# A change to a kernel

A Trainium2 kernel in raw Bass. Each change is traced through the code before it is run; then its result is given, and at the end why.

## The inputs

The reference program's inputs, by name, type and shape:

~~~text
x: float32 [32, 32, 512]
cond_128: float32 [32, 128]
fside_S_0: float32 [32]
L0_cond_weight: float32 [32, 8, 9]
L0_cond_c_weight: float32 [32, 128]
L0_ffn_router_w: float32 [512, 16]
L0_ffn_router_b: float32 [16]
L0_ffn_router_bias: float32 [16]
L0_ffn_ew1: float32 [16, 512, 128]
L0_ffn_eb1: float32 [16, 128]
L0_ffn_ew2: float32 [16, 512, 128]
L0_ffn_eb2: float32 [16, 128]
L0_ffn_ew3: float32 [16, 128, 512]
L0_ffn_eb3: float32 [16, 512]
L0_ffn_sw1: float32 [512, 256]
L0_ffn_sb1: float32 [256]
L0_ffn_sw2: float32 [512, 256]
L0_ffn_sb2: float32 [256]
L0_ffn_sw3: float32 [256, 512]
L0_ffn_sb3: float32 [512]
L1_cond_W0: float32 [128, 128]
L1_cond_b0: float32 [128]
L1_cond_W1: float32 [128, 128]
L1_cond_b1: float32 [128]
L1_cond_W2: float32 [128, 8]
L1_cond_b2: float32 [8]
L1_cond_weight: float32 [8, 32, 32, 1]
L1_cond_bias_k: float32 [8, 32]
L1_ffn_qweight: int32 [8, 512, 16]
L1_ffn_lut4: float32 [512, 16]
L1_ffn_lut8: float32 [512, 256]
L1_ffn_bias: float32 [512]
~~~

## The kernel

This version passes the check below. Parts that the changes do not touch are left out, as marked.

~~~python
from contextlib import ExitStack
import numpy as np
import concourse.bass as bass
from concourse import mybir
F32 = mybir.dt.float32
BF16 = mybir.dt.bfloat16
F32R = mybir.dt.float32r
I32 = mybir.dt.int32
U8 = mybir.dt.uint8
F8 = mybir.dt.float8e4
ALU = mybir.AluOpType
ACT = mybir.ActivationFunctionType
X = mybir.AxisListType.X
P = 128
N, C, L = 32, 32, 512
T = N * C
TT = T // P
NT = P // C
TAPS, GROUPS = 9, 4
S = 4
NB = L // S
D = 128
E, INTER, TOPK = 16, 128, 2
EG = 4
MC = 2
KE = 8
KT = KE * C // P
ET = TOPK * T // P + E - 1
TILE_LOOPS = (ET - 1) // 4 - 1
O = 512
OI = P // 8
QT = O // OI
G8 = 8
NG = O // G8
BITS_LOOP = (QT - 1) // TILE_LOOPS
BITS_FIRST = QT - BITS_LOOP * TILE_LOOPS
PARTS = 3
HALVES = 2
BLOCK = P // G8
NBLOCK = NG // BLOCK
LT = L // P
BIG = 3.0e38
EST_SQ = 64.0 ** 2 + 2.0 ** -11
SMALL = [("cT", N), ("cwT", C), ("W0", D), ("W1", D), ("W2", KE), ("b0", 1), ("b1", 1), ("sb1", MC), ("sb2", MC),
         ("wk", KT * C), ("rw", S * E), ("convb", C), ("b2", KE), ("bk", C), ("rb", E), ("rbias", E)]
CONST = [("ident", P), ("iota", P), ("rev", E), ("thr", TT), ("tri", E * E), ("blk", NT), ("dmask", C), ("pidx", 1),
         ("tbase", TT), ("ksel", KT * P), ("upper", P), ("mhi", 2 * P), ("mlo", 2 * P), ("mbias", 1), ("ones8", G8)]
def spans(table):
    at, out = 0, {}
    for name, width in table:
        out[name] = slice(at, at + width)
        at += width
    return out, at
SM, SMALL_W = spans(SMALL)
CO, CONST_W = spans(CONST)
def bc(ap, axis, n):
    u = ap.unsqueeze(axis)
    shape = list(u.shape)
    shape[axis] = n
    return u.to_broadcast(shape)
class Region:
    def __init__(self, flat, at=0):
        self.flat, self.at = flat, at
    def __call__(self, shape, dt=F32):
        size = int(np.prod(shape[1:]))
        words = size * mybir.dt.size(dt) // 4
        ap = self.flat[0:shape[0], self.at:self.at + words]
        self.at += words
        assert self.at <= self.flat.shape[1]
        if dt != self.flat.dtype:
            ap = ap.bitcast(dt)
        names = " ".join(f"d{i}" for i in range(len(shape) - 1))
        return ap.rearrange(f"p ({names}) -> p {names}", **{f"d{i}": n for i, n in enumerate(shape[1:])})
def build(nc, A):
    with ExitStack() as ctx:
        def sb(name, shape, dt=F32):
            return ctx.enter_context(nc.sbuf_tensor(name, shape, dt))
        def sem(name):
            return ctx.enter_context(nc.semaphore(name))
        psum = ctx.enter_context(nc.psum_tensor("psum", [P, 8, 512], F32))
        bank = [psum[:, i] for i in range(8)]
        xc_rows = nc.dram_tensor("xc_rows", (T, L), F32, kind="Internal").ap()
        y_slots = nc.dram_tensor("y_slots", (ET * P, L), F32, kind="Internal").ap()
# ... lines 84 to 163 left out
        after_al = Region(ctxrep[:])
        qw = after_al([P, QT, L // 32], I32)
        lut4 = after_al([P, NG, G8])
        bits = Region(x4[:].rearrange("p n b -> p (n b)"))([P, QT, L], U8)
        lut4_parts = Region(diag[:].rearrange("p n c -> p (n c)"))([P, NG, PARTS, G8], BF16)
        bits_now = [Region(sw3[:].rearrange("p m l -> p (m l)"), 4 * P + P * i)([P, L], U8) for i in range(2)]
        match = Region(wconv[:].rearrange("p d m -> p (d m)"))([P, 2, 2, P], BF16)
# ... lines 171 to 266 left out
        s_l8hi = sem("table_rounded")
        s_l8 = sem("table_halves_ready")
        s_place = sem("placing_ones_ready")
        s_now = [sem(f"bits_moved{i}") for i in range(2)]
        s_mh = sem("high_nibbles_matched")
        s_ml = sem("low_nibbles_matched")
        s_hi = sem("high_onehot_ready")
        s_lo = sem("low_onehot_ready")
        s_G = sem("table_rows_summed")
        s_prod = sem("values_chosen")
# ... lines 277 to 301 left out
        def over_tiles(eng, step, last):
            for i in range(4):
                step(0, i)
            with eng.Fori(1, 1 + TILE_LOOPS) as u:
                for i in range(4):
                    step(u, i)
            for k in range(4 * (1 + TILE_LOOPS), last + 1):
                step(k // 4, k % 4)
        block = ctx.enter_context(nc.Block())
        @block.sync
        def _(sp):
# ... lines 313 to 330 left out
            def move_bits(u, par):
                t = 2 * u + par
                if not isinstance(t, int) or t >= 2:
                    sp.wait_ge(s_ml, 2 * t - 2)
                sp.dma_start(bits_now[par], bits[:, bass.ds(t, 1)].rearrange("p a i -> p (a i)")).then_inc(s_now[par], 16)
            def tables(u, par):
                t = 2 * u + par
                sp.wait_ge(s_l8, t - 1)
                sp.dma_start(lut8[par], A["lut8"][bass.ds(t, 1)].rearrange("a p g m -> p (a g) m")).then_inc(s_lut8[par], 16)
            def step(u, i):
                k, kk, par = 4 * u + i, 2 * u + i // 2, i % 2
                if not isinstance(k, int) or k < ET:
                    if not isinstance(k, int) or k >= 2:
                        sp.wait_ge(s_hb, k - 1)
                    e = sp.value_load(expert_of_tile[0:1, bass.ds(k, 1)], min_val=0, max_val=E - 1)
                    sp.dma_start(b12rep[par], A["b12"][bass.ds(e, 1), :].partition_broadcast(P)).then_inc(s_b12[par], 16)
                if not isinstance(k, int) or k >= 2:
                    sp.wait_ge(s_ye, k - 1)
                    sp.dma_start(y_slots[bass.ds((k - 2) * P, P), :], y_sb[par]).then_inc(s_yw[par], 16)
# ... lines 350 to 354 left out
            sp.dma_start(ybias, A["ybias"].partition_broadcast(P)).then_inc(s_ybias, 16)
            with sp.Fori(1, QT // 2) as u:
                for par in range(2):
                    tables(u, par)
# ... lines 359 to 388 left out
            def gather_back(n):
                t, c = n // TOPK, n % TOPK
                nc.gpsimd.indirect_dma_start(yg[n % 4], None, y_slots,
                                             bass.IndirectOffsetOnAxis(slot_i[:, c, t:t + 1], 0)).then_inc(s_back[n % 4], 16)
# ... lines 393 to 405 left out
                        pool.wait_ge(s_comb, n + 1)
                        gather_back(n + 4)
                pool.wait_ge(s_comb, TOPK * (t + 1))
                nc.gpsimd.tensor_tensor(xb[:, t], x_rows[:, t], ybias, ALU.add).then_inc(s_xb, 1)
        @block.scalar
        def _(act):
            act.dma_start(const[:], A["const"]).then_inc(s_const, 16)
            act.wait_ge(s_small, 16)
            act.wait_ge(s_h1, 1)
            nc.scalar.activation(h1T[:], bank[6][:, 0:N], ACT.Gelu, bias=sm["b0"]).then_inc(s_h1T, 1)
            act.wait_ge(s_h2, 1)
            nc.scalar.activation(h2T[:], bank[6][:, 0:N], ACT.Gelu, bias=sm["b1"]).then_inc(s_h2T, 1)
            for h in range(2):
                act.wait_ge(s_ctxrep_mm, h + 1)
                nc.scalar.activation(ctxrep[:, 512 * h:512 * h + 512], bank[4 + 3 * h], ACT.Copy).then_inc(s_ctxrep, 1)
            def stage_rows(t):
                act.wait_ge(s_turn, t + 1)
                if t >= 2:
                    act.wait_ge(s_xcw[t % 2], 16 * (t // 2))
                nc.scalar.activation(xc_stage[:, t % 2], bank[2 + t % 2], ACT.Copy).then_inc(s_stage, 1)
                act.wait_ge(s_stage, t + 1)
                act.dma_start(xc_rows[P * t:P * t + P, :], xc_stage[:, t % 2]).then_inc(s_xcw[t % 2], 16)
            for t in range(4):
                stage_rows(t)
            act.wait_ge(s_attm, 1)
            nc.scalar.activation(att[:], attw[:, 0:KE], ACT.Exp, accum_out=attw[:, KE + 1:KE + 2]).then_inc(s_attex, 1)
            for t in range(4, TT):
                stage_rows(t)
            act.wait_ge(s_attTp, 1)
            nc.scalar.activation(attT[:], bank[6][0:KE, 0:N], ACT.Copy).then_inc(s_attT, 1)
            act.wait_ge(s_rm, 1)
            nc.scalar.activation(ra[:], rbuf[:], ACT.Exp).then_inc(s_rexp, 1)
            def shared_silu(n):
                act.wait_ge(s_sup, n + 1)
                if n >= 2:
                    act.wait_ge(s_hs, n - 1)
                nc.scalar.activation(silu_s[:, n % 2], bank[2 * (n % 2)], ACT.Silu,
                                     bias=sm["sb1"][:, n % MC:n % MC + 1]).then_inc(s_silu, 1)
            shared_silu(0)
            shared_silu(1)
            for h in range(2):
                act.wait_ge(s_agg, h + 2)
                nc.scalar.activation(aggbrep[:, 512 * h:512 * h + 512], bank[6 + h], ACT.Copy).then_inc(s_aggbrep, 1)
            shared_silu(2)
            for h in range(2):
                act.wait_ge(s_gTp, h + 1)
                nc.scalar.activation(gateT[:, 512 * h:512 * h + 512], bank[5 - h][0:E + 1, :], ACT.Copy).then_inc(s_gT, 1)
            shared_silu(3)
            def turned_rows(kk, par):
                k = 2 * kk + par
                act.wait_ge(s_xTp, k + 1)
                if not isinstance(k, int) or k >= 2:
                    act.wait_ge(s_up, k - 1)
                nc.scalar.activation(xgT[par].rearrange("p j t -> p (j t)"), bank[par], ACT.Copy).then_inc(s_xTe, 1)
            def step(u, i):
                k, kk, par = 4 * u + i, 2 * u + i // 2, i % 2
                if not isinstance(k, int) or k + 1 < ET:
                    turned_rows(kk + par, 1 - par)
                if not isinstance(k, int) or k >= 2:
                    act.wait_ge(s_down, k - 1)
                    if not isinstance(k, int) or k >= 4:
                        act.wait_ge(s_yw[par], 16 * (kk - 1))
                    nc.scalar.activation(y_sb[par], bank[5 + par], ACT.Copy).then_inc(s_ye, 1)
                if not isinstance(k, int) or k < ET:
                    act.wait_ge(s_hb, k + 1)
                    if not isinstance(k, int) or k >= 2:
                        act.wait_ge(s_hg, k - 1)
                    nc.scalar.activation(sil[par], h12[par][:, 0:INTER], ACT.Silu).then_inc(s_hsilu, 1)
            act.wait_ge(s_z, TT)
            for t in range(2):
                act.dma_start(lut8[t], A["lut8"][t].rearrange("p g m -> p g m")).then_inc(s_lut8[t], 16)
            turned_rows(0, 0)
            over_tiles(act, step, ET + 1)
            def round_table(u, par):
                act.wait_ge(s_lut8[par], 16 * (u + 1))
                nc.scalar.activation(lut8_halves[par][:, 0], lut8[par], ACT.Copy).then_inc(s_l8hi, 1)
            def step(r, i):
                g = BLOCK * r + i
                act.wait_ge(s_mh, g + 1)
                nc.scalar.activation(hot_hi[i % 2], bank[0], ACT.Relu, bias=co["mbias"]).then_inc(s_hi, 1)
                act.wait_ge(s_ml, g + 1)
                nc.scalar.activation(hot_lo[i % 4], bank[1], ACT.Relu, bias=co["mbias"]).then_inc(s_lo, 1)
                if i % 2 == 0 and (not isinstance(g, int) or 2 <= g < NG - 2):
                    round_table(BLOCK // 4 * r + (i // 2 + 1) // 2, (i // 2 + 1) % 2)
            def copy_rows(r):
                act.wait_ge(s_wblock, r + 1)
                nc.scalar.activation(w_rows[:, bass.ds(r, 1)].rearrange("p a l -> p (a l)"), bank[6],
                                     ACT.Copy).then_inc(s_wrows, 1)
            act.wait_ge(s_up, ET)
            round_table(0, 0)
            round_table(0, 1)
            step(0, 0)
            step(0, 1)
            with act.Fori(0, NBLOCK - 1) as r:
                for i in range(2, BLOCK + 2):
                    step(r, i)
                copy_rows(r)
            for i in range(2, BLOCK):
                step(NBLOCK - 1, i)
            act.wait_ge(s_wlfree, QT + 1)
            nc.scalar.activation(wTl[:, 0], wTl_sum, ACT.Copy).then_inc(s_whi, 1)
            copy_rows(NBLOCK - 1)
            for j in range(LT):
                act.wait_ge(s_wTp, j + 1)
                nc.scalar.activation(wTh[:, 0, j], bank[5 - j], ACT.Copy).then_inc(s_whi, 1)
            def round_input(t):
                act.wait_ge(s_aT, t + 1)
                if t >= 2:
                    act.wait_ge(s_ymm, 2 * t - 2)
                nc.scalar.activation(aT_halves[t % 2][:, 0], aT[t % 2], ACT.Copy).then_inc(s_aThi, 1)
            round_input(0)
            act.wait_ge(s_aT, 1)
            nc.scalar.activation(sq[0].rearrange("p j t -> p (j t)"), aT[0].rearrange("p j t -> p (j t)"),
                                 ACT.Square).then_inc(s_sq, 1)
            for t in range(TT):
                if t + 1 < TT:
                    round_input(t + 1)
                    if t >= 1:
                        act.wait_ge(s_sqsum, t)
                    nc.scalar.activation(sq[(t + 1) % 2].rearrange("p j t -> p (j t)"),
                                         aT[(t + 1) % 2].rearrange("p j t -> p (j t)"), ACT.Square).then_inc(s_sq, 1)
                act.wait_ge(s_ymm, 2 * t + 1)
                if t >= 2:
                    act.wait_ge(s_out[t % 2], 16 * (t // 2))
                nc.scalar.activation(ysel[t % 2], bank[6 + t % 2], ACT.Copy).then_inc(s_ylc, 1)
        @block.vector
        def _(dve):
            chain = [0]
            def link(ins):
                chain[0] += 1
                ins.then_inc(s_v, 1)
                dve.wait_ge(s_v, chain[0])
            v = nc.vector
            dve.wait_ge(s_small, 16)
            dve.wait_ge(s_const, 16)
            dve.wait_ge(s_ctx, 1)
            link(v.tensor_tensor(ctxb[:], bank[5][0:N, 0:C], sm["convb"][0:N], ALU.add))
            v.tensor_tensor(diag[0:N], bc(ctxb[:], 1, N), bc(ident[0:N, 0:N], 2, C), ALU.mult).then_inc(s_diag, 1)
            def conv_out(t):
                dve.wait_ge(s_conv, t + 1)
                if t == 0:
                    dve.wait_ge(s_ctxrep, 2)
                cr = ctxrep[:, P * t:P * t + P].rearrange("p (n c) -> p n c", n=NT)
                v.tensor_tensor(
                    xcT[:, :, P * t:P * t + P].rearrange("p j (n c) -> p n j c", n=NT),
                    bank[t % 2].rearrange("p (n j c) -> p n j c", n=NT, j=S),
                    bc(cr, 2, S), ALU.add).then_inc(s_xcT, 1)
            for t in range(4):
                conv_out(t)
            dve.wait_ge(s_attl, 1)
            link(v.tensor_tensor(attw[:, 0:KE], bank[5][0:N, 0:KE], sm["b2"][0:N], ALU.add))
            link(v.tensor_reduce(attw[:, KE:KE + 1], attw[:, 0:KE], X, ALU.max))
            v.tensor_scalar(attw[:, 0:KE], attw[:, 0:KE], attw[:, KE:KE + 1], None, ALU.subtract).then_inc(s_attm, 1)
            for t in range(4, TT):
                conv_out(t)
            dve.wait_ge(s_attex, 1)
            link(v.reciprocal(attw[:, KE + 2:KE + 3], attw[:, KE + 1:KE + 2]))
            v.tensor_scalar(att[:], att[:], attw[:, KE + 2:KE + 3], None, ALU.mult).then_inc(s_att, 1)
            v.tensor_copy(match[:, 0].rearrange("p a m -> p (a m)"), co["mhi"]).then_inc(s_match, 1)
            v.tensor_copy(match[:, 1].rearrange("p a m -> p (a m)"), co["mlo"]).then_inc(s_match, 1)
            dve.wait_ge(s_logit, 1)
            link(v.tensor_tensor(score[:], bank[4][:, 0:TT * E].rearrange("p (t e) -> p t e", t=TT),
                                 bc(sm["rb"], 1, TT), ALU.add))
            link(v.tensor_reduce(r1[:], score[:], X, ALU.max))
            v.tensor_tensor(rbuf[:], score[:], bc(r1[:], 2, E), ALU.subtract).then_inc(s_rm, 1)
            dve.wait_ge(s_attrep, 2)
# ... lines 572 to 581 left out
            def first_max(out, m, n, a, b):
                link(v.tensor_reduce(r1[:], m, X, ALU.max))
                link(v.tensor_tensor(a, m, bc(r1[:], 2, n), ALU.is_equal))
                link(v.tensor_tensor(b, a, bc(co["rev"][:, 0:n], 1, TT), ALU.mult))
                link(v.tensor_reduce(r2[:], b, X, ALU.max))
                link(v.tensor_tensor(out, b, bc(r2[:], 2, n), ALU.is_equal))
# ... lines 588 to 610 left out
            def shared_hidden(n):
                half, m = n // MC, n % MC
                dve.wait_ge(s_silu, n + 1)
                v.scalar_tensor_tensor(hs[:, m, 512 * half:512 * half + 512], bank[2 * (n % 2) + 1],
                                       sm["sb2"][:, m:m + 1], silu_s[:, n % 2], ALU.add, ALU.mult).then_inc(s_hs, 1)
# ... lines 616 to 624 left out
            link(v.tensor_tensor(ra[:], bank[7][:, 0:TT * E].rearrange("p (t e) -> p t e", t=TT),
                                 bc(tstart[:], 1, TT), ALU.add))
            for c in range(TOPK):
                link(v.tensor_tensor(rc[:], pick[c][:], ra[:], ALU.mult))
                link(v.tensor_reduce(slot_f[:, c], rc[:], X, ALU.add))
            link(v.tensor_copy(slot_i[:], slot_f[:]))
            link(v.tensor_scalar(sq_i[:], slot_i[:], 7, None, ALU.logical_shift_right))
            link(v.tensor_scalar(sr_i[:], slot_i[:], P - 1, None, ALU.bitwise_and))
            link(v.tensor_copy(sq_f[:], sq_i[:]))
            link(v.tensor_copy(sr_f[:], sr_i[:]))
            for c in range(TOPK):
                link(v.tensor_tensor(onehot_r[:, c], bc(co["iota"], 1, TT), bc(sr_f[:, c], 2, P), ALU.is_equal))
                link(v.tensor_tensor(onehot_q[:, c], bc(co["iota"][:, 0:32], 1, TT), bc(sq_f[:, c], 2, 32), ALU.is_equal))
                v.tensor_scalar(tok_p[:, c], onehot_q[:, c], co["pidx"], None, ALU.mult).then_inc(s_hots, 1)
                v.tensor_tensor(tok_t[:, c], onehot_q[:, c], bc(co["tbase"], 2, 32), ALU.mult).then_inc(s_hots, 1)
            link(v.tensor_tensor(eidw[:], bc(tend[:], 1, 32), bc(co["iota"][:, 0:32], 2, E), ALU.is_le))
            link(v.tensor_reduce(eid_f[:], eidw[:], X, ALU.add))
            v.tensor_scalar(expert_of_tile[:], eid_f[:], float(E - 1), None, ALU.min).then_inc(s_route, 1)
            shared_hidden(2)
            shared_hidden(3)
            dve.wait_ge(s_toks, 1)
            v.tensor_copy(tok_of_slot[:], bank[4][:, 0:32]).then_inc(s_route, 1)
            def make_bit(t, tiles, n):
                move = (6 - n % 8, ALU.logical_shift_left) if n % 8 < 7 else (1, ALU.logical_shift_right)
                packed_bytes = qw[:, bass.ds(t, tiles)].rearrange("p t w -> p (t w)").bitcast(U8)
                packed_bytes = packed_bytes.rearrange("p (w b) -> p w b", b=4)
                out = bits[:, bass.ds(t, tiles)].rearrange("p t (w s) -> p (t w) s", s=32)
                ins = v.tensor_scalar(out[:, :, n], packed_bytes[:, :, n // 8], move[0], 0x40, move[1], ALU.bitwise_and)
                if n == 31:
                    ins.then_inc(s_bits, 1)
            def split_lut4(k):
                ins = v.tensor_copy(lut4_parts[:, :, k], lut4)
                if k == PARTS - 1:
                    ins.then_inc(s_l4p, 1)
                else:
                    link(ins)
                    link(v.tensor_tensor(lut4, lut4, lut4_parts[:, :, k], ALU.subtract))
            dve.wait_ge(s_xrows, 16)
            for t in range(TT):
                if t >= 4:
                    dve.wait_ge(s_q, 16)
                    for n in range(8 * (t - 4), 8 * (t - 4) + 8):
                        make_bit(0, BITS_FIRST, n)
                dve.wait_ge(s_z, t + 1)
                v.tensor_tensor(x_rows[:, t], x_rows[:, t], bank[t % 4], ALU.add).then_inc(s_zadd, 1)
            def step(u, i):
                k, kk, par = 4 * u + i, 2 * u + i // 2, i % 2
                if not isinstance(k, int) or k >= 1:
                    dve.wait_ge(s_hTp, k)
                    if not isinstance(k, int) or k >= 3:
                        dve.wait_ge(s_down, k - 2)
                    v.tensor_copy(hidT[1 - par], bank[4][:, 0:P]).then_inc(s_hTe, 1)
                if not isinstance(k, int):
                    for n in range(8 * i, 8 * i + 8):
                        make_bit(BITS_LOOP * u + BITS_FIRST - BITS_LOOP, BITS_LOOP, n)
                elif 1 <= k <= PARTS:
                    dve.wait_ge(s_l4, 16)
                    split_lut4(k - 1)
                if not isinstance(k, int) or k < ET:
                    dve.wait_ge(s_up, k + 1)
                    dve.wait_ge(s_b12[par], 16 * (kk + 1))
                    if not isinstance(k, int) or k >= 2:
                        dve.wait_ge(s_hg, k - 1)
                    v.tensor_tensor(h12[par], bank[2 + par][:, 0:2 * INTER], b12rep[par], ALU.add).then_inc(s_hb, 1)
                    dve.wait_ge(s_hsilu, k + 1)
                    v.tensor_tensor(hid[par], sil[par], h12[par][:, INTER:2 * INTER], ALU.mult).then_inc(s_hg, 1)
            over_tiles(dve, step, ET)
            link(v.tensor_scalar(place, co["pidx"].to_broadcast([P, 2 * P - G8]), 0.0, None, ALU.mult))
            v.tensor_copy(place[:, P - G8:P], co["ones8"]).then_inc(s_place, 1)
            def split_table(t, par):
                dve.wait_ge(s_l8hi, t + 1)
                v.tensor_tensor(lut8_halves[par][:, 1], lut8[par], lut8_halves[par][:, 0].bitcast(F32),
                                ALU.subtract).then_inc(s_l8, 1)
            def copy_weights(t):
                dve.wait_ge(s_wl, t + 1)
                v.tensor_reduce(wTl_sum[:, :, bass.ds(OI * t, OI)].rearrange("p i (g c) -> p i g c", g=2),
                                bank[7][:, 0:LT * 2 * PARTS * G8].rearrange("p (i g k c) -> p i g c k", g=2, k=PARTS, c=G8),
                                X, ALU.add).then_inc(s_wlfree, 1)
            def step(r, i):
                g = BLOCK * r + i
                t = BLOCK // 2 * r + i // 2
                dve.wait_ge(s_G, g + 1)
                dve.wait_ge(s_lo, g + 1)
                v.tensor_tensor(prod[i % 2], bc(hot_lo[i % 4], 1, HALVES), psum[:, 2 + 2 * (i % 2):4 + 2 * (i % 2)],
                                ALU.mult).then_inc(s_prod, 1)
                if i % 2 == 1 and (not isinstance(g, int) or t + 2 < QT):
                    split_table(t + 2, i // 2 % 2)
                if i % 2 == 0 and (not isinstance(g, int) or g >= 1):
                    copy_weights(t - 1)
            v.memset(r1[:], 0.0).then_inc(s_wrows, 1)
            v.memset(r2[:], 0.0).then_inc(s_wlfree, 1)
            split_table(0, 0)
            split_table(1, 1)
            step(0, 0)
            with dve.Fori(0, NBLOCK - 1) as r:
                for i in range(1, BLOCK + 1):
                    step(r, i)
            for i in range(1, BLOCK):
                step(NBLOCK - 1, i)
            copy_weights(QT - 1)
            dve.wait_ge(s_whi, 1)
            dve.wait_ge(s_wlfree, QT + 1)
            v.tensor_tensor(wTl[:, 1], wTl_sum, wTl[:, 0].bitcast(F32), ALU.subtract).then_inc(s_wlo, 1)
            for j in range(LT):
                dve.wait_ge(s_whi, j + 2)
                v.tensor_tensor(wTh[:, 1, j], bank[5 - j], wTh[:, 0, j].bitcast(F32), ALU.subtract).then_inc(s_wlo, 1)
            def linear_in(t):
                dve.wait_ge(s_amm, t + 1)
                if t >= 2:
                    dve.wait_ge(s_aTlo, t - 1)
                    dve.wait_ge(s_sq, t - 1)
                v.tensor_tensor(aT[t % 2], bank[t % 2].rearrange("p (j k) -> p j k", j=LT),
                                bc(aggbrep[:, P * t:P * t + P], 1, LT), ALU.add).then_inc(s_aT, 1)
                dve.wait_ge(s_aThi, t + 1)
                v.tensor_tensor(aT_halves[t % 2][:, 1], aT[t % 2], aT_halves[t % 2][:, 0].bitcast(F32),
                                ALU.subtract).then_inc(s_aTlo, 1)
            def add_squares(t):
                dve.wait_ge(s_sq, t + 1)
                if t >= 2:
                    dve.wait_ge(s_norm, t - 1)
                v.tensor_reduce(sq_sum[t % 2], sq[t % 2].rearrange("p j t -> p t j"), X, ALU.add).then_inc(s_sqsum, 1)
            linear_in(0)
            add_squares(0)
            for t in range(TT):
                dve.wait_ge(s_norm, t + 1)
                v.tensor_scalar(high[t % 2], bank[5][:, 0:1], EST_SQ, None, ALU.is_gt).then_inc(s_high, 1)
                if t + 1 < TT:
                    linear_in(t + 1)
                    add_squares(t + 1)
                dve.wait_ge(s_ylc, t + 1)
                dve.wait_ge(s_ymm, 2 * t + 2)
                dve.wait_ge(s_high, t + 1)
                v.copy_predicated(ysel[t % 2], high[t % 2].to_broadcast([P, L]), bank[3 + t % 2]).then_inc(s_ysel, 1)
                dve.wait_ge(s_ysel, t + 1)
                dve.wait_ge(s_xb, t + 1)
                v.tensor_tensor(ysel[t % 2], ysel[t % 2], xb[:, t], ALU.add).then_inc(s_yout, 1)
        @block.tensor
        def _(pe):
            mm = nc.tensor.matmul
            pe.wait_ge(s_small, 16)
            mm(bank[5][0:N, 0:C], sm["cT"], sm["cwT"], start=True, stop=True).then_inc(s_ctx, 1)
            mm(bank[6][:, 0:N], sm["W0"], sm["cT"], start=True, stop=True).then_inc(s_h1, 1)
            pe.wait_ge(s_h1T, 1)
            mm(bank[6][:, 0:N], sm["W1"], h1T[:], start=True, stop=True).then_inc(s_h2, 1)
            pe.wait_ge(s_ones, 3)
            pe.wait_ge(s_diag, 1)
            for h in range(2):
                mm(bank[4 + 3 * h], ones[0:N, :], diag[0:N, 16 * h:16 * h + 16, :].rearrange("p n c -> p (n c)"),
                   start=True, stop=True).then_inc(s_ctxrep_mm, 1)
            pe.wait_ge(s_wconv, 16)
            def conv(t):
                pe.wait_ge(s_x4[t // 2], 16)
                if t >= 2:
                    pe.wait_ge(s_xcT, t - 1)
                for k in range(NT):
                    for d in range(3):
                        last = mm(bank[t % 2][:, P * k:P * k + P], x4[:, NT * t + k, d:d + NB], wconv[:, d],
                                  start=(d == 0), stop=(d == 2))
                last.then_inc(s_conv, 1)
            def turn(t):
                pe.wait_ge(s_xcT, t + 1)
                if t == 0:
                    pe.wait_ge(s_const, 16)
                    pe.wait_ge(s_ctxrep, 1)
                if t >= 2:
                    pe.wait_ge(s_stage, t - 1)
                for j in range(S):
                    last = nc.tensor.transpose(bank[2 + t % 2][:, P * j:P * j + P], xcT[:, j, P * t:P * t + P], ident)
                last.then_inc(s_turn, 1)
                for j in range(S):
                    last = mm(bank[4][:, E * t:E * t + E], xcT[:, j, P * t:P * t + P], sm["rw"][:, E * j:E * j + E],
                              start=(j == 0), stop=(j == S - 1))
# ... lines 797 to 819 left out
            def shared_down(t):
                pe.wait_ge(s_hs, 2 if t < 4 else 4)
                if t < 4:
                    pe.wait_ge(s_gT, 2)
                else:
                    pe.wait_ge(s_zadd, t - 3)
                for m in range(MC):
                    mm(bank[t % 4], hs[:, m, P * t:P * t + P], sw3[:, m], start=(m == 0), stop=False)
                mm(bank[t % 4], gateT[:, P * t:P * t + P], b3x[:], start=False, stop=True).then_inc(s_z, 1)
# ... lines 829 to 844 left out
                mm(bank[6 + h], ones[0:N, :], diag[0:N, 16 * h:16 * h + 16, :].rearrange("p n c -> p (n c)"),
                   start=True, stop=True).then_inc(s_agg, 1)
            pe.wait_ge(s_sel, 1)
            pe.wait_ge(s_masks, 1)
            pe.wait_ge(s_aggbrep, 2)
            sel = sel_bf[:].rearrange("p t e -> p (t e)")
            mm(bank[7][:, 0:TT * E], upper_bf[:], sel, start=True, stop=False)
            for t in range(1, TT):
                last = mm(bank[7][:, t * E:TT * E], ones_bf[:], sel[:, 0:(TT - t) * E], start=False, stop=(t == TT - 1))
            last.then_inc(s_rank, 1)
            for t in range(TT):
                last = mm(bank[6][:, 0:E], ones_bf[:], sel[:, t * E:t * E + E], start=(t == 0), stop=(t == TT - 1))
            last.then_inc(s_rank, 1)
            shared_up(2)
            pe.wait_ge(s_gate, 1)
            pe.wait_ge(s_bd, 1)
            for h in range(2):
                for t in range(4 * h, 4 * h + 4):
                    last = nc.tensor.transpose(bank[5 - h][0:E + 1, P * (t % 4):P * (t % 4) + P], gate17[:, t], ident)
                last.then_inc(s_gTp, 1)
            shared_up(3)
            pe.wait_ge(s_b3, 16)
            pe.wait_ge(s_hs, 4)
            for t in range(4):
                shared_down(t)
            pe.wait_ge(s_hots, 4)
            n = 0
            for c in range(TOPK):
                for t in range(TT):
                    for part in (tok_p, tok_t):
                        last = mm(bank[4][:, 0:32], onehot_r[:, c, t], part[:, c, t],
                                  start=(n == 0), stop=(n == 2 * TOPK * TT - 1))
                        n += 1
            last.then_inc(s_toks, 1)
            for t in range(4, TT):
                shared_down(t)
            pe.wait_ge(s_w, 16 * E)
            pe.wait_ge(s_zadd, TT)
            pe.wait_ge(s_route, 2)
            def turn_rows(u, i):
                k, par = 4 * u + i, i % 2
                pe.wait_ge(s_gather[i], 16 * (u + 1))
                if not isinstance(k, int) or k >= 2:
                    pe.wait_ge(s_xTe, k - 1)
                for j in range(S):
                    last = nc.tensor.transpose(bank[par][:, P * j:P * j + P], xg[i][:, P * j:P * j + P], ident)
                last.then_inc(s_xTp, 1)
            def expert_of(k):
                return pe.value_load(expert_of_tile[0:1, bass.ds(k, 1)], min_val=0, max_val=E - 1)
            def step(u, i):
                k, kk, par = 4 * u + i, 2 * u + i // 2, i % 2
                if not isinstance(k, int) or k >= 2:
                    e_down = expert_of(k - 2)
                if not isinstance(k, int) or k < ET:
                    e_up = expert_of(k)
                if not isinstance(k, int) or k + 1 < ET:
                    turn_rows(u + (i + 1) // 4, (i + 1) % 4)
                if not isinstance(k, int) or k >= 2:
                    pe.wait_ge(s_hTe, k - 1)
                    if not isinstance(k, int) or k >= 4:
                        pe.wait_ge(s_ye, k - 3)
                    mm(bank[5 + par], hidT[par], w3[:, bass.ds(e_down, 1), :].rearrange("p a l -> p (a l)"),
                       start=True, stop=True).then_inc(s_down, 1)
                if not isinstance(k, int) or 1 <= k <= ET:
                    pe.wait_ge(s_hg, k)
                    nc.tensor.transpose(bank[4][:, 0:P], hid[1 - par], ident).then_inc(s_hTp, 1)
                if not isinstance(k, int) or k < ET:
                    pe.wait_ge(s_xTe, k + 1)
                    if not isinstance(k, int) or k >= 2:
                        pe.wait_ge(s_hb, k - 1)
                    for j in range(S):
                        last = mm(bank[2 + par][:, 0:2 * INTER], xgT[par][:, j],
                                  w12[:, bass.ds(e_up, 1), j, :].rearrange("p a m -> p (a m)"),
                                  start=(j == 0), stop=(j == S - 1))
                    last.then_inc(s_up, 1)
            turn_rows(0, 0)
            over_tiles(pe, step, ET)
            last_down = lambda: step((ET + 1) // 4, (ET + 1) % 4)
            def match_high(j, par):
                mm(bank[0], match[:, 0, par], bits_now[j].bitcast(F8), start=True, stop=True).then_inc(s_mh, 1)
            def match_low(j, par):
                mm(bank[1], match[:, 1, par], bits_now[j].bitcast(F8), start=True, stop=True).then_inc(s_ml, 1)
            def look_up(g, t, i):
                pe.wait_ge(s_hi, g + 1)
                if i % 2 == 0:
                    pe.wait_ge(s_l8, t + 1)
                for h in range(HALVES):
                    last = mm(bank[2 + 2 * (i % 2) + h], lut8_halves[i // 2 % 2][:, h, i % 2], hot_hi[i % 2],
                              start=True, stop=True)
                last.then_inc(s_G, 1)
            def dequantise(r, i):
                g = BLOCK * r + i
                t = BLOCK // 2 * r + i // 2
                more = lambda n: not isinstance(g, int) or g + n < NG
                if more(2) and i % 2 == 0:
                    n = i // 2 + 1
                    pe.wait_ge(s_now[n % 2], 16 * (BLOCK // 4 * r + n // 2 + 1))
                if more(1):
                    look_up(g + 1, BLOCK // 2 * r + (i + 1) // 2, (i + 1) % BLOCK)
                if more(2):
                    match_high((i // 2 + 1) % 2, i % 2)
                pe.wait_ge(s_lo, min(g + 2, NG) if isinstance(g, int) else g + 2)
                if i % 2 == 0:
                    pe.wait_ge(s_wlfree, t + 1)
                for j in range(LT):
                    at = PARTS * G8 * (2 * j + i % 2)
                    last = mm(bank[7][:, at:at + PARTS * G8], hot_lo[i % 4][:, P * j:P * j + P],
                              lut4_parts[:, bass.ds(g, 1)].rearrange("p a k c -> p (a k c)"), start=True, stop=True)
                if i % 2 == 1:
                    last.then_inc(s_wl, 1)
                if more(2):
                    match_low((i // 2 + 1) % 2, i % 2)
                pe.wait_ge(s_prod, g + 1)
                if i == 0:
                    pe.wait_ge(s_wrows, r + 1)
                for h in range(HALVES):
                    last = mm(bank[6], place[:, P - G8 - G8 * i:2 * P - G8 - G8 * i], prod[i % 2][:, h],
                              start=(i == 0 and h == 0), stop=(i == BLOCK - 1 and h == HALVES - 1))
                if i == BLOCK - 1:
                    last.then_inc(s_wblock, 1)
            pe.wait_ge(s_match, 2)
            pe.wait_ge(s_l4p, 1)
            pe.wait_ge(s_now[0], 16)
            match_high(0, 0)
            match_low(0, 0)
            last_down()
            pe.wait_ge(s_hi, 1)
            match_high(0, 1)
            look_up(0, 0, 0)
            pe.wait_ge(s_lo, 1)
            match_low(0, 1)
            pe.wait_ge(s_ye, ET)
            pe.wait_ge(s_place, 1)
            with pe.Fori(0, NBLOCK - 1) as r:
                for i in range(BLOCK):
                    dequantise(r, i)
            for i in range(BLOCK):
                dequantise(NBLOCK - 1, i)
            pe.wait_ge(s_wrows, NBLOCK + 1)
            for j in range(LT):
                for r in range(NBLOCK):
                    last = nc.tensor.transpose(bank[5 - j][:, P * r:P * r + P], w_rows[:, r, P * j:P * j + P], ident)
                last.then_inc(s_wTp, 1)
            def linear_in(t):
                pe.wait_ge(s_comb, TOPK * (t + 1))
                if t >= 2:
                    pe.wait_ge(s_aT, t - 1)
                for j in range(LT):
                    last = mm(bank[t % 2][:, P * j:P * j + P], x_rows[:, t, P * j:P * j + P], bd[:, t], start=True, stop=True)
                last.then_inc(s_amm, 1)
            linear_in(0)
            for t in range(TT):
                if t + 1 < TT:
                    linear_in(t + 1)
                pe.wait_ge(s_aTlo, t + 1)
                if t >= 2:
                    pe.wait_ge(s_ylc, t - 1)
                    pe.wait_ge(s_ysel, t - 1)
                for b, w, ready in ((6, wTl, 1), (3, wTh, 1 + LT)):
                    pe.wait_ge(s_wlo, ready)
                    terms = [(j, ha, hw) for j in range(LT) for ha, hw in ((1, 0), (0, 1), (0, 0))]
                    for n, (j, ha, hw) in enumerate(terms):
                        last = mm(bank[b + t % 2], aT_halves[t % 2][:, ha, j], w[:, hw, j],
                                  start=(n == 0), stop=(n == len(terms) - 1))
                    last.then_inc(s_ymm, 1)
                    if b == 6:
                        pe.wait_ge(s_sqsum, t + 1)
                        if t == 0:
                            pe.wait_ge(s_wlo, 2)
                        else:
                            pe.wait_ge(s_high, t)
                        mm(bank[5][:, 0:1], sq_sum[t % 2], ones[:, 0:1], start=True, stop=True).then_inc(s_norm, 1)
def conv_weights(w):
    out = np.zeros((S, C, 3, S, C), w.dtype)
    pad, per = TAPS // 2, C // GROUPS
    for o in range(C):
        g = o // per
        for j in range(S):
            for k in range(TAPS):
                rel = j + k - pad
                out[rel % S, g * per:(g + 1) * per, rel // S + 1, j, o] = w[o, :, k]
    return out.reshape(P, 3, P)
def packed(table, parts, dtype=np.float32):
    at, width = spans(table)
    out = np.zeros((P, width), dtype)
    for name, a in parts.items():
        a = a.reshape(a.shape[0], -1)
        out[:a.shape[0], at[name].start:at[name].start + a.shape[1]] = a
    return out
def constants():
    p = np.arange(P)
    bits = lambda x, k: x >> k & 1
    match = np.zeros((2, P, 2, P), np.float32)
    for half in range(2):
        for plane in range(4):
            for par in range(2):
                for o in range(G8):
                    row = (4 * half + plane) * OI + par * G8 + o
                    match[half, row, par, 16 * o:16 * o + 16] = np.where(bits(np.arange(16), plane), 0.5, -0.5)
    ksel = np.zeros((KE, KT, KE // KT, C), np.float32)
    for k in range(KE):
        ksel[k, k // (KE // KT), k % (KE // KT)] = 1
    ones = np.array([bin(x).count("1") for x in range(16)])
    return packed(CONST, {
        "ident": np.eye(P), "iota": np.tile(p, (P, 1)), "rev": np.tile(E - np.arange(E), (P, 1)),
        "thr": np.tile(P * np.arange(TT), (P, 1)), "tri": np.tile(np.tri(E, k=-1).reshape(-1), (P, 1)),
        "blk": p[:, None] // C == np.arange(NT), "dmask": p[:, None] % C == np.arange(C), "pidx": p[:, None],
        "tbase": np.tile(P * np.arange(TT), (P, 1)), "ksel": ksel, "upper": p[:, None] < p,
        "mlo": match[0], "mhi": match[1], "mbias": 1 - ones[p % 16][:, None], "ones8": p[:, None] // 16 == np.arange(G8)})
def layout(i):
    a = {k: np.ascontiguousarray(v) for k, v in i.items()}
    rep = lambda v, n=P: np.broadcast_to(v, (n,) + v.shape)
    x4 = np.zeros((S, C, N, NB + 2), a["x"].dtype)
    x4[..., 1:NB + 1] = a["x"].reshape(N, C, NB, S).transpose(3, 1, 0, 2)
# ... lines 1059 to 1061 left out
    q = a["L1_ffn_qweight"]
    lut8 = np.zeros((NG, G8, 16, G8, 16), a["L1_ffn_lut8"].dtype)
    lut4 = np.zeros((G8, 16, NG, G8), a["L1_ffn_lut4"].dtype)
    l8 = a["L1_ffn_lut8"].reshape(NG, G8, 16, 16)
    l4 = a["L1_ffn_lut4"].reshape(NG, G8, 16)
    for o in range(G8):
        lut8[:, o, :, o, :] = l8[:, o]
# ... lines 1069 to 1076 left out
    return {
# ... lines 1078 to 1081 left out
        "b12": np.concatenate([a["L0_ffn_eb1"], a["L0_ffn_eb2"]], -1),
        "q": q.reshape(8, QT, OI, L // 32).transpose(0, 2, 1, 3).reshape(P, QT, L // 32),
        "lut8": lut8.reshape(QT, 2, P, P).transpose(0, 2, 1, 3), "lut4": lut4.reshape(P, NG, G8), "ybias": a["L1_ffn_bias"],
    }
def kernel(**inputs):
# ... lines 1087 to 1090 left out
    for name, a in layout(inputs).items():
        a = np.ascontiguousarray(a)
        arrays[f"in_{name}"] = a
        A[name] = nc.dram_tensor(f"in_{name}", a.shape, mybir.dt.from_np(a.dtype), kind="ExternalInput").ap()
    A["out"] = nc.dram_tensor("out", (T, L), F32, kind="ExternalOutput").ap()
# ... lines 1096 to 1099 left out
~~~

## The check

Each version is built for the chip and then run in the instruction-level simulator with its race detector on. The run must end, and the outputs must be finite and agree with the reference within bounds. A version can fail by a data race, a semaphore race, a deadlock, NaN or inf, wrong values, a read of memory that it has not written, or a refusal by the build. The simulator fills memory that was never written with NaN and refuses most reads of bytes that still belong to an earlier tile.

## Change 1, to the kernel above

~~~diff
--- before.py
+++ after.py
@@ -704,7 +704,6 @@
                 g = BLOCK * r + i
                 t = BLOCK // 2 * r + i // 2
                 dve.wait_ge(s_G, g + 1)
-                dve.wait_ge(s_lo, g + 1)
                 v.tensor_tensor(prod[i % 2], bc(hot_lo[i % 4], 1, HALVES), psum[:, 2 + 2 * (i % 2):4 + 2 * (i % 2)],
                                 ALU.mult).then_inc(s_prod, 1)
                 if i % 2 == 1 and (not isinstance(g, int) or t + 2 < QT):
@@ -924,8 +923,7 @@
                 mm(bank[0], match[:, 0, par], bits_now[j].bitcast(F8), start=True, stop=True).then_inc(s_mh, 1)
             def match_low(j, par):
                 mm(bank[1], match[:, 1, par], bits_now[j].bitcast(F8), start=True, stop=True).then_inc(s_ml, 1)
-            def look_up(g, t, i):
-                pe.wait_ge(s_hi, g + 1)
+            def look_up(t, i):
                 if i % 2 == 0:
                     pe.wait_ge(s_l8, t + 1)
                 for h in range(HALVES):
@@ -936,14 +934,21 @@
                 g = BLOCK * r + i
                 t = BLOCK // 2 * r + i // 2
                 more = lambda n: not isinstance(g, int) or g + n < NG
-                if more(2) and i % 2 == 0:
-                    n = i // 2 + 1
-                    pe.wait_ge(s_now[n % 2], 16 * (BLOCK // 4 * r + n // 2 + 1))
                 if more(1):
-                    look_up(g + 1, BLOCK // 2 * r + (i + 1) // 2, (i + 1) % BLOCK)
+                    pe.wait_ge(s_hi, g + 2)
                 if more(2):
+                    if i % 2 == 0:
+                        n = i // 2 + 1
+                        pe.wait_ge(s_now[n % 2], 16 * (BLOCK // 4 * r + n // 2 + 1))
+                    pe.nop()
                     match_high((i // 2 + 1) % 2, i % 2)
-                pe.wait_ge(s_lo, min(g + 2, NG) if isinstance(g, int) else g + 2)
+                if more(1):
+                    pe.wait_ge(s_lo, g + 2)
+                if more(2):
+                    pe.nop()
+                    match_low((i // 2 + 1) % 2, i % 2)
+                if more(1):
+                    look_up(BLOCK // 2 * r + (i + 1) // 2, (i + 1) % BLOCK)
                 if i % 2 == 0:
                     pe.wait_ge(s_wlfree, t + 1)
                 for j in range(LT):
@@ -952,8 +957,6 @@
                               lut4_parts[:, bass.ds(g, 1)].rearrange("p a k c -> p (a k c)"), start=True, stop=True)
                 if i % 2 == 1:
                     last.then_inc(s_wl, 1)
-                if more(2):
-                    match_low((i // 2 + 1) % 2, i % 2)
                 pe.wait_ge(s_prod, g + 1)
                 if i == 0:
                     pe.wait_ge(s_wrows, r + 1)
@@ -970,9 +973,9 @@
             last_down()
             pe.wait_ge(s_hi, 1)
             match_high(0, 1)
-            look_up(0, 0, 0)
             pe.wait_ge(s_lo, 1)
             match_low(0, 1)
+            look_up(0, 0)
             pe.wait_ge(s_ye, ET)
             pe.wait_ge(s_place, 1)
             with pe.Fori(0, NBLOCK - 1) as r:
~~~

### Trace

1. The diff in order.
 - DVE `step`: drops `dve.wait_ge(s_lo, g + 1)` before the product that reads `hot_lo[i % 4]` and banks 2 to 5.
 - `look_up`: loses parameter `g` and `pe.wait_ge(s_hi, g + 1)`; it still reads `lut8_halves` and `hot_hi`, writes banks 2/3 or 4/5, and increments `s_G`.
 - `dequantise`: the order becomes wait `s_hi`, wait `s_now`, nop, `match_high`, wait `s_lo`, nop, `match_low`, `look_up`, then the bank 7 matmuls. Before, it was `look_up`, `match_high`, wait `s_lo`, bank 7, `match_low`.
 - Prologue: `look_up(0, 0)` moves behind `pe.wait_ge(s_lo, 1)` and `match_low(0, 1)`.

2. Sizes: NG = 64, QT = 32, BLOCK = 16, NBLOCK = 4. At step g, PE now issues match_high(g+2), match_low(g+2), look_up(g+1), bank 7 for g, then the placing matmuls for g. The TensorE page of the Trainium skill states that MATMULs start and complete in program order, so an increment on one matmul covers earlier matmuls but none that come later.

3. Does the DVE product for g still have `hot_lo` for g? It waits for `s_G` to reach g+1, which look_up(g) supplies. For g = 0, `pe.wait_ge(s_lo, 1)` stands before `look_up(0, 0)`. For g = 1, dequantise(0) waits for `s_lo` 2 before look_up(1). For g = 63, dequantise(62) has `more(1)` true and waits for 64. The order passes from ACT through PE to DVE, so the removed wait is covered.

4. Is `hot_hi` ready for look_up(g+1)? `pe.wait_ge(s_hi, g + 2)` stands at the top of the step under the same `more(1)`. For g = 0 the prologue has `pe.wait_ge(s_hi, 1)` before it. All call sites have the new two-argument form. Closed.

5. Are banks 0 and 1 free? match_high(g+2) overwrites what ACT read for g+1; `s_hi` g+2 says that read is complete. match_low(g+2) likewise follows `s_lo` g+2. At g = 62 and 63 neither match is issued. The two nops carry no increment, so no completion is claimed from a sequencer instruction. Closed.

6. Are the banks of look_up(g+1) free? Their last reader is prod(g-1), and dequantise(g-1) ended with `pe.wait_ge(s_prod, g + 1)` evaluated at g-1, which is g. For g = 0, look_up(1) uses banks 4 and 5, behind `pe.wait_ge(s_ye, ET)`. Closed.

7. Is `hot_hi[g % 2]` free when ACT writes it? ACT waits for `s_mh` g+1, from match_high(g) in dequantise(g-2). The old contents were read by look_up(g-2), issued in dequantise(g-3), or in the prologue for g = 2. That lies earlier in PE order, so the write is safe.

8. Is `hot_lo[g % 4]` free? ACT waits for `s_ml` g+1, from match_low(g) in dequantise(g-2). Before that, dequantise(g-3) waited for `s_prod` g-2, which includes prod(g-4), and the bank 7 matmuls of g-4 lie earlier on PE. In the loop, i = 16 and 17 give slots 0 and 1, consistent with g % 4. Safe.

9. Bits: `sp.wait_ge(s_ml, 2 * t - 2)` covers match_low(2t-3), and match_high(2t-3) stands before it on PE. The `s_now` wait precedes both matches of an even step with unchanged values. Closed.

10. Who protects the first half of `lut8_halves` against ACT? `round_table` writes `lut8_halves[par][:, 0]`. ACT calls it at even i after `act.wait_ge(s_mh, g + 1)` and `act.wait_ge(s_ml, g + 1)`, for table g/2+1. That slot held table g/2-1, which look_up(g-2) and look_up(g-1) read.
 First trip, g = 2 (r = 0, i = 2): the call is `round_table(1, 0)` and overwrites slot 0, all of half 0. ACT has seen `s_mh` 3 and `s_ml` 3, both from dequantise(0).
 In the old order dequantise(0) issued look_up(1) before match_low(2), so `s_ml` 3 implied that look_up(1) was complete. In the new order match_low(2) comes first and look_up(1) after it. That look-up has i = 1 and reads `lut8_halves[i // 2 % 2][:, h, i % 2]`, which is slot 0, halves 0 and 1, column block 1. Half 0, block 1 is among the bytes ACT rewrites.

11. Does another wait order the pair?
 - `act.wait_ge(s_lut8[par], 16 * (u + 1))` gives `s_lut8[0]` 32: SP's load of table 2, which waited only for `s_l8` ≥ 1, that is split_table(0). That precedes look_up(0), so it says nothing of look_up(1).
 - look_up(1) reports only through `s_G`, on which ACT has no printed wait here. `s_prod`, which follows it, is waited on by PE alone in the printed lines.
 - `copy_rows` waits for `s_wblock` only at a block's end, after this call.
 - ACT's own relu for g = 2 takes time but is not an order.
 None of these closes it.

12. A middle trip, r = 1, i = 8, g = 24: `round_table(6, 1)` writes table 13 into slot 1 after `s_ml` 25 from dequantise(22). look_up(23) comes after match_low(24) there and reads table 11 in slot 1. The last call, at g = 60, writes table 31 over table 29, which look_up(59) reads after match_low(60). The same gap repeats on every even g from 2 to 60.

13. Half 1 of the table: DVE's `split_table(t + 2, ...)` at g = 2t+1 follows its `s_G` 2t+2 wait, so both look-ups of the old table are complete. Only half 0 is exposed.

14. Can the new order lock? Before look_up(g+1), PE waits for ACT's low one-hot of g+1, which needs match_low(g+1), issued one step earlier. ACT's table wait at g reaches back through SP to `s_l8` g/2, which is split_table(g/2-1): DVE step g-5, or the initial splits. Every wait points backward, so no cycle appears.

15. Forecast: the run should advance without deadlock, and on likely timing PE's look-up may well finish before ACT's relu ends, so values could even be right. What was lost is the order between `round_table` writing `lut8_halves[par][:, 0]` and look_up(g-1) reading it, first at g = 2. No semaphore covers that pair on any schedule, so the race detector should report an SBUF data race.

Verdict before the run: it fails with a data race (chance of passing: 5 in 100).

### Result

The version failed with a data race.

~~~text
RaceCondition: Single-core race (core 0)
WRITE(rounded_early_49) without proper synchronization with prior op READ(rounded_early_49) which is PE instruction #619, but this WRITE is only synchronized with PE instructions through #618.
Prior Instruction I-3284 :  PE Matmult out=[dt.float32@psum_set+2048:[[4096, 128], [1, 512]]] in=[dt.float32r@rounded_early_49_set+1536:[[2048, 128], [1, 512]], dt.float32r@rounded_early_49_set+128:[[2048, 128], [1, 128]]] start_tensor_calc=True stop_tensor_calc=True tile_size=(128, 128) tile_position=(0, 0) 
Current Instruction I-948 : ACT Activation wait:S[lut8_loaded0]>=R[Activation_tmp_945] out=[dt.float32r@rounded_early_49_set:[[2048, 128], [1, 256]]] in=[dt.float32@sw3_set:[[1024, 128], [1, 256]], 0, 1, 0] func=ActivationFunctionType.Copy  update:S[table_rounded]++1
~~~

## Trying a fix

Step 10 found it: PE #619 reads `rounded_early_49` at +128 and writes bank 4 (+2048), matching look_up(1) with h = 0; ACT's I-948 writes 256 elements at 0 after `lut8_loaded0`. ACT must wait for `s_G` g before each `round_table` call in `step`.

~~~diff
--- before.py
+++ after.py
@@ -487,4 +487,5 @@
                 nc.scalar.activation(hot_lo[i % 4], bank[1], ACT.Relu, bias=co["mbias"]).then_inc(s_lo, 1)
                 if i % 2 == 0 and (not isinstance(g, int) or 2 <= g < NG - 2):
+                    act.wait_ge(s_G, g)
                     round_table(BLOCK // 4 * r + (i // 2 + 1) // 2, (i // 2 + 1) % 2)
             def copy_rows(r):
~~~

`s_G` reaches g when look_up(g-1) is complete, so both look-ups of the old table precede ACT's write, at every even g from 2 to 60. That odd look-up follows match_low(g) on PE with no wait between, so no cycle forms. Later increments of `s_G` follow the counted ones in PE order, which keeps the new wait free of a semaphore race. The remaining risk is a second fault hidden behind the first. Chance of passing: 91 in 100.

The patched version passed the check.

The run confirms that the added `s_G` wait orders the pair and that no deadlock or second fault follows. The patch cures the fault and keeps the whole change; ACT gives up rounding a table while look_up(g-1) still runs. It was not run on a chip. The cause's "ACT must wait for `s_G` g" is too narrow: a `round_table` call behind ACT's wait for match_low(g+1) would be ordered too.

## Why change 1 failed

The deciding rule comes from the code plus the Trainium skill's TensorE page: matmuls complete in program order, so an increment vouches only for earlier ones. Before the change, look_up(g-1) stood ahead of match_low(g), and ACT's `s_ml` wait protected the table as a side effect. The overview page calls unsynchronised access a real hazard. ACT's preceding relu may hide it in time on a chip; not run.

The trace in hindsight. Step 10 decided it, and step 11 is confirmed: neither the `s_lut8` wait nor any other covered the read. The recounts hold: table 13 in slot 1 at g = 24, table 31 over table 29 at g = 60, and DVE step g-5 in step 14. The run of change 1 stopped at the race, so step 15's guess about right values is not settled for that version. The patched version, with the same PE order and one more ACT wait, ran to its end with values within bounds; change 1 has no wait that the patched version lacks, so this bears out step 14's absence of deadlock. Steps 10 and 11 did not rest on left-out lines.

To carry over. When a change moves a matmul ahead of another on PE, list every wait on the moved matmul's semaphore and check which reads and writes, now issued later, it had also been vouching for, here the table slot that ACT rewrites.
